# Conditioned mixture of experts, LSTM and leaky recurrent scan over chunked tokens

A Trainium2 kernel in raw Bass, and a series of changes to it. Each change is traced through the code, then its result is given.

The sequence is cut into 32 chunks of 16 steps, and `rounds` walks rounds k from -3 to 33, each round holding several chunks at different stages: chunk k+3 enters and is routed, k+2 runs its ten feed-forward units, k+1 gets its gate inputs, k runs the LSTM, and k-1 and k-2 run the scan and the store. Each engine has its own instruction stream, all but the Sync engine's going through the same 16 steps `u`, and counting semaphores, whose targets come mostly from `Chunk.count`, order the streams against each other. The step tables `PIECES_AT` and `HALVES_AT` spread the matrix products over the steps, and `HID_AT` and `SUM_AT` place the work on their results. Most matrix products use fp16 high and low halves and add up in PSUM (`up_ps`, `tok_ps`, `gates_ps`, `scan_ps`), while most chunk data lies in slots chosen by `c.ring`, which is the chunk number modulo 2.

## The inputs

The reference program's inputs, by name, type and shape:

~~~text
x: float32 [8, 512, 256]
cond_1024: float32 [8, 256]
L0_cond_W1: float32 [256, 256]
L0_cond_b1: float32 [256]
L0_cond_W2: float32 [256, 256]
L0_cond_b2: float32 [256]
L1_cond_router_W: float32 [512, 8]
L1_cond_router_bias: float32 [8]
L1_cond_w1: float32 [256, 512]
L1_cond_w3: float32 [256, 512]
L1_cond_w2: float32 [512, 256]
L1_cond_W1e: float32 [8, 256, 256]
L1_cond_W2e: float32 [8, 256, 256]
L2_cond_Wx: float32 [256, 1024]
L2_cond_Wh: float32 [256, 1024]
L2_cond_b: float32 [1024]
L3_cond_W: float32 [256, 512]
L3_cond_b: float32 [256]
L3_cond_alpha: float32 [256]
~~~

## The kernel

This version passes the check below. Parts that the changes do not touch are left out, as marked.

~~~python
from contextlib import ExitStack
import numpy as np
import concourse.bass as bass
from concourse import mybir
F32, F16, BF16, U32 = mybir.dt.float32, mybir.dt.float16, mybir.dt.bfloat16, mybir.dt.uint32
ALU = mybir.AluOpType
ACT = mybir.ActivationFunctionType
B, T, D = 8, 512, 256
P = 128
KD = D // P
STEPS = 16
TOK = STEPS * B
CHUNKS = T // STEPS
HS, HE, E = 512, 256, 8
GATES = 4 * KD
SCALE = 256.0
SHARED = 2
UNITS = SHARED + E
PIECES = [("up", q, n) for q in range(SHARED) for n in range(4)]
for q in range(UNITS):
    PIECES += [("down", q, n) for n in range(2)]
    if q + 2 < UNITS:
        PIECES += [("up", q + 2, n) for n in range(2)]
PIECES_AT = [3, 3, 2, 3, 3, 3, 3, 2, 3, 3, 3, 3, 3, 3, 2, 2]
HALVES_AT = [0] * 3 + [1] * 10 + [2] * 3
assert len(PIECES_AT) == len(HALVES_AT) == STEPS
assert sum(PIECES_AT) == len(PIECES) and sum(HALVES_AT) == 2 * GATES
LAG = 2
Z, Z_LOW, SUM_TURN, X2, X2_SPLIT = 0, 1, 0, 1, 2
X_TURN, X1, X1_SPLIT, ROUTER, LOGITS, POW, ROUTING = 1, 2, 3, 3, 4, 5, 6
Y, Y_TURN, Y_STORE = (4, 6), 7, 8
def step_after(kind, q):
    last = max(n for n, p in enumerate(PIECES) if p[:2] == (kind, q))
    return next(u for u in range(STEPS) if last < sum(PIECES_AT[:u + 1])) + 1
GLU_AT = [step_after("up", q) for q in range(SHARED)]
HID_AT = [step_after("up", q) + (q < SHARED) for q in range(UNITS)]
SUM_AT = [step_after("down", q) for q in range(UNITS)]
class Chunk:
    def __init__(self, i, c):
        self.i, self.c = i, c
    def __add__(self, n):
        return Chunk(self.i, self.c + n)
    @property
    def ring(self):
        return self.c % 2
    def count(self, per_chunk, more=0):
        n = self.c * per_chunk + more
        return n if self.i is None else self.i * (2 * per_chunk) + n
    def pairs(self, per_pair, more=0):
        n = self.c // 2 * per_pair + more
        return n if self.i is None else self.i * per_pair + n
    def real(self):
        return self.i is not None or 0 <= self.c < CHUNKS
def wait(eng, sem, count):
    if not isinstance(count, int) or count > 0:
        eng.wait_ge(sem, count)
def scan_at(k, u):
    return (k + -1, u - LAG) if u >= LAG else (k + -2, u + STEPS - LAG)
def rounds(eng, round_):
    looped = (CHUNKS - 5) // 2
    for k in range(-3, 2):
        round_(Chunk(None, k))
    with eng.Fori(0, looped) as i:
        round_(Chunk(i, 2))
        round_(Chunk(i, 3))
    for k in range(2 + 2 * looped, CHUNKS + 2):
        round_(Chunk(None, k))
def build(nc, x, cond, L0_W1, L0_b1, L0_W2, L0_b2, router_W, router_b, w1, w3, w2, W1e, W2e,
          Wx, Wh, lstm_b, L3_W, L3_b, L3_alpha, out):
    with ExitStack() as ctx:
        def sb(name, shape, dt=F32):
            return ctx.enter_context(nc.sbuf_tensor(name, shape, dt))
        def pb(name, shape):
            return ctx.enter_context(nc.psum_tensor(name, shape, F32))
        def sem(name):
            return ctx.enter_context(nc.semaphore(name))
# ... lines 77 to 96 left out
        def pair(name, shape):
            return sb(name + "_hi", shape, F16), sb(name + "_lo", shape, F16)
# ... lines 99 to 104 left out
        NB = 4 * D + D
# ... lines 106 to 116 left out
        sig = sb("sig", [P, 2, KD, B])
        hid_gate = sb("hid_gate", [P, KD, B])
        two_plus_gate = sb("two_plus_gate", [P, KD, B])
        cond_logits = sb("cond_logits", [P, E])
        x_in = sb("x_in", [P, 2, D])
        x1T = sb("x1T", [P, 2, KD, TOK])
        x2T = sb("x2T", [P, 2, KD, TOK])
        x1_p, x2_p, z_p = pair("x1", [P, 2, KD, TOK]), pair("x2", [P, KD, TOK]), pair("z", [P, KD, TOK])
        gate_tanh = sb("gate_tanh", [P, 2, 2 * TOK])
        glu_tmp = sb("glu_tmp", [P, SHARED, 2 * TOK])
        hid = sb("hid", [P, 2, 2 * TOK])
        hid_p = pair("hid", [P, 2, 2 * TOK])
        moe_sum = sb("moe_sum", [P, D])
        neg_logits = sb("neg_logits", [P, E])
        exp_neg = sb("exp_neg", [P, E])
        exp_plus = sb("exp_plus", [P, E])
        scores = sb("scores", [P, E])
        biased = sb("biased", [P, E])
        best = sb("best", [P, E])
# ... lines 136 to 149 left out
        HB = KD * B
# ... lines 151 to 181 left out
        bias_chain = sem("bias_chain")
        x_turned, x1_ready = sem("x_turned"), sem("x1_ready")
        x1_high, x1_low, x2_high, x2_low = sem("x1_high"), sem("x1_low"), sem("x2_high"), sem("x2_low")
        router_done, logits_ready, exp_ready = sem("router_done"), sem("logits_ready"), sem("exp_ready")
        route = sem("route")
        up_done = sem("up_done")
        tanh_ready, glu_half = sem("tanh_ready"), sem("glu_half")
        gelu_done = sem("gelu_done")
        hid_ready = sem("hid_ready")
        shared_ready = sem("shared_ready")
        down_done, sum_done = sem("down_done"), sem("sum_done")
        sum_turned, x2_ready = sem("sum_turned"), sem("x2_ready")
        gates_done, gates_act = sem("gates_done"), sem("gates_act")
        parts_done, cell_done, tanh_done = sem("parts_done"), sem("cell_done"), sem("tanh_done")
        hi_ready, lo_ready = sem("hi_ready"), sem("lo_ready")
        h2_ready = sem("h2_ready")
        z_ready, z_split = sem("z_ready"), sem("z_split")
        s_done, s_sig, s_gated, s_pre_done = sem("s_done"), sem("s_sig"), sem("s_gated"), sem("s_pre_done")
        s_hi_ready, s_lo_ready, leaked_ready = sem("s_hi_ready"), sem("s_lo_ready"), sem("leaked_ready")
        s_hist_ready = sem("s_hist_ready")
        y_ready, y_turned, y_out_ready = sem("y_ready"), sem("y_turned"), sem("y_out_ready")
        W_GATE = 16 * 8
        ROUTE = 14
        G = 3 * D
        SPLITS = [(w1_p, slice(None), w1_sb, SCALE, 0), (w3_p, slice(None), w3_sb, SCALE, 1),
                  (w2_p, slice(None), w2_sb, SCALE, 2), (W1e_p, slice(None), W1e_sb, SCALE, 3),
                  (W2e_p, slice(None), W2e_sb, SCALE, 4),
                  (Wx_p, slice(0, G), Wx_sb, SCALE, 5), (Wx_p, slice(G, 4 * D), Wx_sb, 2 * SCALE, 5),
                  (Wh_p, slice(0, G), Wh_sb, SCALE / 2, 6), (Wh_p, slice(G, 4 * D), Wh_sb, SCALE, 6)]
        LEAK_SPLITS = [(Ws_p, gates_ps[0]), (Wz_p, gates_ps[1])]
        MOE_SPLITS = 5
        def wait_hid(eng, c, q):
            if 0 <= q < SHARED:
                wait(eng, shared_ready, c.count(SHARED, q + 1))
            else:
                wait(eng, hid_ready, c.count(E, q + 1 - (SHARED if q > 0 else 0)))
        block = ctx.enter_context(nc.Block())
        @block.sync
        def _(sp):
            def load(dst, src, s):
                sp.dma_start(dst, src).then_inc(s, 16)
            def load_x(c):
                wait(sp, x_turned, c.count(1, -1))
                src = x[:, bass.ds(c.count(STEPS), STEPS), :]
                sp.dma_start(x_in[:, c.ring, :], src).then_inc(x_here[c.ring], 16)
            load(cond_sb[:, :], cond, w_gate)
            load(gateW1[:, :, :], L0_W1.rearrange("(o p) i -> p o i", p=P), w_gate)
            load(gateW2[:, :, :], L0_W2.rearrange("(o p) i -> p o i", p=P), w_gate)
            load_x(Chunk(None, 0))
            load(w1_sb[:, :, :], w1.rearrange("(k p) n -> p k n", p=P), w_here[0])
            load(w3_sb[:, :, :], w3.rearrange("(k p) n -> p k n", p=P), w_here[1])
            load(w2_sb[:, :, :], w2.rearrange("(k p) n -> p k n", p=P), w_here[2])
            load(W1e_sb[:, :, :], W1e.rearrange("e (k p) n -> p (e k) n", p=P), w_here[3])
            load(W2e_sb[:, :, :], W2e.rearrange("e (k p) n -> p (e k) n", p=P), w_here[4])
            load_x(Chunk(None, 1))
            load(leakW[:, :, :], L3_W.rearrange("(o p) i -> p o i", p=P), w_leak)
            load(Wx_sb[:, :, :], Wx.rearrange("(k p) n -> p k n", p=P), w_here[5])
            load(Wh_sb[:, :, :], Wh.rearrange("(k p) n -> p k n", p=P), w_here[6])
            def round_(k):
                if k.i is not None or k.c >= -1:
                    if (k + 3).real():
                        load_x(k + 3)
                done = k + -2
                if done.real():
                    wait(sp, y_out_ready, done.count(1, 1))
                    dst = out[:, bass.ds(done.count(STEPS), STEPS), :]
                    sp.dma_start(dst, y_out[:, done.ring, :]).then_inc(y_stored[done.ring], 16)
            rounds(sp, round_)
            for r in range(2):
                sp.wait_ge(y_stored[r], 16 * CHUNKS // 2)
        @block.gpsimd
        def _(pool):
            pool.memset(ident[:, :], 0.0).then_inc(consts, 1)
            pool.wait_ge(consts, 1)
            pool.affine_select(out=ident[:, :], in_=ident[:, :], compare_op=ALU.not_equal, fill=1.0,
# ... lines 257 to 265 left out
            pool.wait_ge(hi_ready, 1)
            pool.wait_ge(s_hi_ready, 1)
            pool.tensor_tensor(h_lo[:, 0], cond2[:, :, :], h_hi[:, 0], ALU.subtract).then_inc(lo_ready, 1)
            pool.tensor_tensor(s_lo[:, 0], condT[:, :, :], s_hi[:, 0], ALU.subtract).then_inc(s_lo_ready, 1)
            pool.tensor_tensor(leaked[:, :, :], condT[:, :, :], leak[:, :, :], ALU.mult).then_inc(leaked_ready, 1)
            links = [0]
            def link(ins):
                links[0] += 1
                ins.then_inc(bias_chain, 1)
                pool.wait_ge(bias_chain, links[0])
            pool.wait_ge(w_bias, 16 * 6)
            for cols, factor in ((slice(0, G), SCALE), (slice(G, 4 * D), 2 * SCALE), (slice(4 * D, NB), SCALE)):
                link(pool.tensor_scalar(bias_row[:, cols], bias_row[:, cols], factor, None, ALU.mult))
            link(pool.tensor_copy(bias_1[:, :], bias_row[:, :]))
            link(pool.tensor_tensor(bias_r1[:, :], bias_row[:, :], bias_1[:, :], ALU.subtract))
            link(pool.tensor_copy(bias_2[:, :], bias_r1[:, :]))
            link(pool.tensor_tensor(bias_r2[:, :], bias_r1[:, :], bias_2[:, :], ALU.subtract))
            for row, part in ((0, bias_1), (32, bias_2), (64, bias_r2)):
                link(pool.tensor_copy(bias_parts[row:row + 1, :], part[row:row + 1, :]))
            assert links[0] == BIAS_STEPS
            def round_(k):
                lstm, moe, done, pre, fin = k, k + 2, k + -2, k + 3, k + 1
                for u in range(STEPS):
                    scan, v = scan_at(k, u)
                    if u == X2_SPLIT and fin.real():
                        pool.wait_ge(x2_high, fin.count(1, 1))
                        pool.tensor_tensor(x2_p[1][:, :, :], x2T[:, fin.ring], x2_p[0][:, :, :], ALU.subtract)\
                            .then_inc(x2_low, 1)
                    if u == X1_SPLIT and pre.real():
                        pool.wait_ge(x1_high, pre.count(1, 1))
                        pool.tensor_tensor(x1_p[1][:, pre.ring], x1T[:, pre.ring], x1_p[0][:, pre.ring],
                                           ALU.subtract).then_inc(x1_low, 1)
                    if u in HID_AT[:SHARED] and moe.real():
                        q = HID_AT.index(u)
                        pool.wait_ge(glu_half, moe.count(2 * SHARED, 2 * q + 2))
                        pool.tensor_tensor(hid_p[1][:, q % 2, :], hid[:, q % 2, :], hid_p[0][:, q % 2, :],
                                           ALU.subtract).then_inc(shared_ready, 1)
                    if u == POW and pre.real():
                        pool.wait_ge(logits_ready, pre.count(1, 1))
                        pool.tensor_tensor(exp_neg[:, :], euler[:, :], neg_logits[:, :], ALU.pow)\
                            .then_inc(exp_ready, 1)
                    if u in Y and done.real():
                        h = Y.index(u)
                        wait(pool, y_turned, done.count(1))
                        pool.wait_ge(s_hist_ready, done.count(STEPS, STEPS))
                        pool.tensor_tensor(y[:, h].rearrange("p b t -> p t b"), z[:, done.ring, h],
                                           s_hist[:, done.ring, h], ALU.add).then_inc(y_ready, 1)
                    if lstm.real():
                        pool.wait_ge(h2_ready, lstm.count(STEPS, u + 1))
                        pool.tensor_tensor(h_lo[:, (u + 1) % 2], h2[:, lstm.ring, :, u, :], h_hi[:, (u + 1) % 2],
                                           ALU.subtract).then_inc(lo_ready, 1)
                    if scan.real():
                        pool.wait_ge(s_hist_ready, scan.count(STEPS, v + 1))
                        pool.tensor_tensor(s_lo[:, (v + 1) % 2], s_hist[:, scan.ring, :, v, :],
                                           s_hi[:, (v + 1) % 2], ALU.subtract).then_inc(s_lo_ready, 1)
                        pool.tensor_tensor(leaked[:, :, :], s_hist[:, scan.ring, :, v, :], leak[:, :, :],
                                           ALU.mult).then_inc(leaked_ready, 1)
            rounds(pool, round_)
        @block.scalar
        def _(act):
            def load(dst, src, s):
                act.dma_start(dst, src).then_inc(s, 16)
# ... lines 328 to 335 left out
            for n in range(2):
                act.wait_ge(gate_chain, GC_PRE[n])
                act.activation(sig[:, n], pre[:, n], ACT.Tanh, scale=0.5).then_inc(act_ready, 1)
            def high(dst, src, factor):
                act.activation(dst, src, ACT.Copy, scale=factor).then_inc(w_high, 1)
            def moe_weights():
                for (hi, _), cols, src, factor, n in SPLITS[:MOE_SPLITS]:
                    act.wait_ge(w_here[n], 16)
                    high(hi[:, :, cols], src[:, :, cols], factor)
            def scan_weights():
                for (hi, _), cols, src, factor, n in SPLITS[MOE_SPLITS:]:
                    act.wait_ge(w_here[n], 16)
                    high(hi[:, :, cols], src[:, :, cols], factor)
                act.wait_ge(ps_ready, PR_LEAK)
                for (hi, _), ps in LEAK_SPLITS:
                    high(hi[:, :, :].rearrange("p k n -> p (k n)"),
                         ps[:, 0:4, :].rearrange("p a n -> p (a n)"), SCALE)
            def activate(c, u):
                for q in range(UNITS):
                    if not c.real() or (GLU_AT + HID_AT[SHARED:])[q] != u:
                        continue
                    act.wait_ge(up_done, c.count(UNITS, q + 1))
                    a = up_ps[q % 2][:, 0:2, :].rearrange("p a n -> p (a n)")
                    if q < SHARED:
                        act.activation(gate_tanh[:, q, :], a, ACT.Tanh, scale=0.5 / SCALE)\
                           .then_inc(tanh_ready, 1)
                    else:
                        act.wait_ge(down_done, c.count(UNITS, q - 1))
                        act.activation(hid_p[0][:, q % 2, :], a, ACT.Gelu, scale=1.0 / SCALE)
                        act.activation(hid[:, q % 2, :], a, ACT.Gelu, scale=1.0 / SCALE)\
                           .then_inc(gelu_done, 1)
            def round_(k):
                lstm, moe, done, fin, pre = k, k + 2, k + -2, k + 1, k + 3
                if k.i is None and k.c == -2:
                    moe_weights()
                if k.i is None and k.c == -1:
                    scan_weights()
                for u in range(STEPS):
                    scan, v = scan_at(k, u)
                    activate(moe, u)
                    activate(fin, u + STEPS)
                    if u == Y_STORE and done.real():
                        act.wait_ge(y_turned, done.count(1, 1))
                        wait(act, y_stored[done.ring], done.pairs(16))
                        act.activation(y_out[:, done.ring, :],
                                       gates_ps[fin.ring][:, 6:8, :].rearrange("p a n -> p (a n)"),
                                       ACT.Copy).then_inc(y_out_ready, 1)
                    if u == X2_SPLIT and fin.real():
                        act.wait_ge(x2_ready, fin.count(1, 1))
                        act.activation(x2_p[0][:, :, :], x2T[:, fin.ring], ACT.Copy).then_inc(x2_high, 1)
                    if u == X1_SPLIT and pre.real():
                        act.wait_ge(x1_ready, pre.count(1, 1))
                        act.activation(x1_p[0][:, pre.ring], x1T[:, pre.ring], ACT.Copy).then_inc(x1_high, 1)
                    if lstm.real():
                        act.wait_ge(gates_done, lstm.count(STEPS, u + 1))
                        act.activation(cell_gates[:, u % 2, 0:4 * HB].rearrange("p (j b) -> p j b", b=B),
                                       gates_ps[lstm.ring][:, :, u * B:(u + 1) * B], ACT.Tanh,
                                       scale=0.5 / SCALE).then_inc(gates_act, 1)
                        act.wait_ge(cell_done, lstm.count(STEPS, u + 1))
                        act.activation(tanh_c[:, :], cell_gates[:, (u + 1) % 2, 4 * HB:5 * HB], ACT.Tanh,
                                       scale=0.5).then_inc(tanh_done, 1)
                    if scan.real():
                        act.wait_ge(s_done, scan.count(STEPS, v + 1))
                        act.activation(s_gate[:, :, :], scan_ps[:, 0:KD, v * B:(v + 1) * B], ACT.Tanh,
                                       scale=0.5 / SCALE).then_inc(s_sig, 1)
                        act.wait_ge(s_pre_done, scan.count(STEPS, v + 1))
                        act.activation(s_hi[:, (v + 1) % 2], s_pre[:, :, :], ACT.Tanh).then_inc(s_hi_ready, 1)
                        act.activation(s_hist[:, scan.ring, :, v, :], s_pre[:, :, :], ACT.Tanh)\
                           .then_inc(s_hist_ready, 1)
            rounds(act, round_)
        @block.vector
        def _(dve):
            links = [0]
            def link(ins):
                links[0] += 1
                ins.then_inc(chain, 1)
                dve.wait_ge(chain, links[0])
# ... lines 413 to 416 left out
            dve.tensor_copy(h_hi[:, 0], cond2[:, :, :]).then_inc(hi_ready, 1)
            dve.tensor_copy(s_hi[:, 0], condT[:, :, :]).then_inc(s_hi_ready, 1)
            link(dve.tensor_copy(vecs[:, :], tok_ps[:, HB:HB + 3 * KD]))
            link(dve.tensor_scalar(keep[:, :], vecs[:, 2 * KD:3 * KD], -1.0, 1.0, ALU.mult, ALU.add))
# ... lines 421 to 445 left out
            def low(dst, src, factor, hi):
                highs[0] += 1
                dve.wait_ge(w_high, highs[0])
                dve.scalar_tensor_tensor(out=dst, in0=src, scalar=factor, in1=hi, op0=ALU.mult,
                                         op1=ALU.subtract).then_inc(w_low, 1)
            def moe_weights():
                for (hi, lo), cols, src, factor, n in SPLITS[:MOE_SPLITS]:
                    dve.wait_ge(w_here[n], 16)
                    low(lo[:, :, cols], src[:, :, cols], factor, hi[:, :, cols])
            def scan_weights():
                for (hi, lo), cols, src, factor, n in SPLITS[MOE_SPLITS:]:
                    dve.wait_ge(w_here[n], 16)
                    low(lo[:, :, cols], src[:, :, cols], factor, hi[:, :, cols])
                for (hi, lo), ps in LEAK_SPLITS:
                    low(lo[:, :, :].rearrange("p k n -> p (k n)"), ps[:, 0:4, :].rearrange("p a n -> p (a n)"),
                        SCALE, hi[:, :, :].rearrange("p k n -> p (k n)"))
            def routed(c, n, ins):
                ins.then_inc(route, 1)
                dve.wait_ge(route, c.count(ROUTE, n + 1))
            def routing(c, u):
                if u == LOGITS:
                    dve.wait_ge(router_done, c.count(1, 1))
                    dve.scalar_tensor_tensor(out=neg_logits[:, :], in0=gates_ps[c.ring][:, 4, 0:E], scalar=-1.0,
                                             in1=cond_logits[:, :], op0=ALU.mult, op1=ALU.subtract)\
                       .then_inc(logits_ready, 1)
                if u == ROUTING:
                    dve.wait_ge(exp_ready, c.count(1, 1))
# ... lines 473 to 497 left out
                if u == ROUTING + 6:
                    routed(c, 11, dve.scalar_tensor_tensor(out=norm[:, :], in0=denom[:, :], scalar=1e-9,
                                                           in1=recip[:, :], op0=ALU.is_gt, op1=ALU.mult))
                    dve.tensor_scalar(evened[:, :], chosen[:, :], even[:, 0:1], None, ALU.mult).then_inc(route, 1)
                if u == ROUTING + 7:
                    dve.wait_ge(route, c.count(ROUTE, 13))
# ... lines 504 to 506 left out
            def sum_unit(c, q):
                dve.wait_ge(down_done, c.count(UNITS, q + 1))
                got = tok_ps[:, 0:D]
                if q == 0:
                    ins = dve.tensor_copy(moe_sum[:, :], got)
                elif q < SHARED:
                    dve.wait_ge(sum_done, c.count(UNITS, q))
                    ins = dve.tensor_tensor(moe_sum[:, :], got, moe_sum[:, :], ALU.add)
                else:
                    if q == SHARED:
                        dve.wait_ge(route, c.count(ROUTE, ROUTE))
                    dve.wait_ge(sum_done, c.count(UNITS, q))
                    ins = dve.scalar_tensor_tensor(out=moe_sum[:, :], in0=got,
                                                   scalar=combine[:, c.ring, q - SHARED:q - SHARED + 1],
                                                   in1=moe_sum[:, :], op0=ALU.mult, op1=ALU.add)
                ins.then_inc(sum_done, 1)
            def hid_unit(c, q):
                hi, lo = hid_p[0][:, q % 2, :], hid_p[1][:, q % 2, :]
                if q < SHARED:
                    dve.wait_ge(glu_half, c.count(2 * SHARED, 2 * q + 1))
                    for to in (hi, hid[:, q % 2, :]):
                        ins = dve.scalar_tensor_tensor(out=to, in0=glu_tmp[:, q, :], scalar=0.5 / SCALE ** 2,
                                                       in1=up_ps[q % 2][:, 2:4, :].rearrange("p a n -> p (a n)"),
                                                       op0=ALU.mult, op1=ALU.mult)
                    ins.then_inc(glu_half, 1)
                else:
                    dve.wait_ge(gelu_done, c.count(E, q - SHARED + 1))
                    dve.tensor_tensor(lo, hid[:, q % 2, :], hi, ALU.subtract).then_inc(hid_ready, 1)
            def glu_unit(c, q):
                dve.wait_ge(tanh_ready, c.count(SHARED, q + 1))
                dve.scalar_tensor_tensor(out=glu_tmp[:, q, :], in0=gate_tanh[:, q, :], scalar=1.0,
                                         in1=up_ps[q % 2][:, 0:2, :].rearrange("p a n -> p (a n)"),
                                         op0=ALU.add, op1=ALU.mult).then_inc(glu_half, 1)
            def moe_step(c, u):
                if c.real():
                    for q in range(UNITS):
                        if SUM_AT[q] == u:
                            sum_unit(c, q)
                    for q in range(UNITS):
                        if HID_AT[q] == u:
                            hid_unit(c, q)
                    for q in range(SHARED):
                        if GLU_AT[q] == u:
                            glu_unit(c, q)
            def enter(c, u):
                if u == X1:
                    dve.wait_ge(x_turned, c.count(1, 1))
                    wait(dve, x2_ready, c.count(1, -1))
                    for h in range(KD):
                        ins = dve.tensor_tensor(x1T[:, c.ring, h].rearrange("p (t b) -> p t b", b=B),
                                                gates_ps[c.ring][:, 4 + h, :].rearrange("p (b t) -> p t b", b=B),
                                                two_plus_gate[:, h].unsqueeze(1).broadcast_to([P, STEPS, B]),
                                                ALU.mult)
                    ins.then_inc(x1_ready, 1)
                routing(c, u)
            def round_(k):
                lstm, last, moe, fin, pre = k, k + -1, k + 2, k + 1, k + 3
                if k.i is None and k.c == -2:
                    moe_weights()
                if k.i is None and k.c == -1:
                    scan_weights()
                for u in range(STEPS):
                    scan, v = scan_at(k, u)
                    moe_step(fin, u + STEPS)
                    if u == Z and last.real():
                        dve.wait_ge(h2_ready, last.count(STEPS, STEPS))
                        for to in (z_p[0][:, :, :], z[:, last.ring].rearrange("p k t b -> p k (t b)")):
                            ins = dve.scalar_tensor_tensor(
                                out=to.rearrange("p k n -> p (k n)"),
                                in0=h2[:, last.ring].rearrange("p k t b -> p (k t b)"), scalar=0.5,
                                in1=x2T[:, last.ring].rearrange("p k n -> p (k n)"), op0=ALU.mult, op1=ALU.add)
                        ins.then_inc(z_ready, 1)
                    if u == Z_LOW and last.real():
                        dve.wait_ge(z_ready, last.count(1, 1))
                        dve.tensor_tensor(z_p[1][:, :, :], z[:, last.ring].rearrange("p k t b -> p k (t b)"),
                                          z_p[0][:, :, :], ALU.subtract).then_inc(z_split, 1)
                    if u == X2 and fin.real():
                        dve.wait_ge(sum_turned, fin.count(1, 1))
                        dve.scalar_tensor_tensor(out=x2T[:, fin.ring].rearrange("p k n -> p (k n)"),
                                                 in0=gates_ps[fin.ring][:, 0:2, :].rearrange("p a n -> p (a n)"),
                                                 scalar=1.0 / (3.0 * SCALE),
                                                 in1=x1T[:, fin.ring].rearrange("p k n -> p (k n)"),
                                                 op0=ALU.mult, op1=ALU.add).then_inc(x2_ready, 1)
                    moe_step(moe, u)
                    if pre.real():
                        enter(pre, u)
                    if lstm.real():
                        now, then = cell_gates[:, u % 2], cell_gates[:, (u + 1) % 2]
                        dve.wait_ge(gates_act, lstm.count(STEPS, u + 1))
                        dve.scalar_tensor_tensor(out=parts[:, :], in0=now[:, 0:2 * HB], scalar=1.0,
                                                 in1=now[:, 3 * HB:5 * HB], op0=ALU.add, op1=ALU.mult)\
                           .then_inc(parts_done, 1)
                        dve.wait_ge(parts_done, lstm.count(STEPS, u + 1))
                        dve.scalar_tensor_tensor(out=then[:, 4 * HB:5 * HB], in0=parts[:, HB:2 * HB], scalar=0.5,
                                                 in1=parts[:, 0:HB], op0=ALU.mult, op1=ALU.add)\
                           .then_inc(cell_done, 1)
                        dve.wait_ge(tanh_done, lstm.count(STEPS, u + 1))
                        o = now[:, 2 * HB:3 * HB].rearrange("p (k b) -> p k b", b=B)
                        tc = tanh_c[:, :].rearrange("p (k b) -> p k b", b=B)
                        dve.scalar_tensor_tensor(out=h_hi[:, (u + 1) % 2], in0=o, scalar=1.0, in1=tc,
                                                 op0=ALU.add, op1=ALU.mult).then_inc(hi_ready, 1)
                        dve.scalar_tensor_tensor(out=h2[:, lstm.ring, :, u, :], in0=o, scalar=1.0, in1=tc,
                                                 op0=ALU.add, op1=ALU.mult).then_inc(h2_ready, 1)
                    if scan.real():
                        dve.wait_ge(s_sig, scan.count(STEPS, v + 1))
                        dve.scalar_tensor_tensor(out=gated[:, :, :], in0=s_gate[:, :, :], scalar=1.0,
                                                 in1=z[:, scan.ring, :, v, :], op0=ALU.add, op1=ALU.mult)\
                           .then_inc(s_gated, 1)
                        dve.wait_ge(s_gated, scan.count(STEPS, v + 1))
                        dve.wait_ge(leaked_ready, scan.count(STEPS, v + 1))
                        dve.scalar_tensor_tensor(out=s_pre[:, :, :], in0=gated[:, :, :], scalar=0.5,
                                                 in1=leaked[:, :, :], op0=ALU.mult, op1=ALU.add)\
                           .then_inc(s_pre_done, 1)
            rounds(dve, round_)
        @block.tensor
        def _(pe):
# ... lines 623 to 654 left out
            def add(to, w, a, start=False):
                return mm(to, w, a, start=start, stop=True, skip_group_check=True)
            def add_split(to, W, a, start=False):
                add(to, W[0], a[0], start=start)
                add(to, W[1], a[0])
                return add(to, W[0], a[1])
            def gate_inputs(c, u):
                turned, stored = c + 2, c + -3
                if u == HALVES_AT.index(1):
                    if c.i is None and c.c == 0:
                        pe.wait_ge(bias_chain, BIAS_STEPS)
                        pe.wait_ge(w_low, len(SPLITS) + len(LEAK_SPLITS))
                    pe.wait_ge(x2_low, c.count(1, 1))
                ps = gates_ps[c.ring]
                for half in range(sum(HALVES_AT[:u]), sum(HALVES_AT[:u + 1])):
                    j, k = half // 2, half % 2
                    tile = slice(P * j, P * (j + 1))
                    if half == GATES and turned.real():
                        pe.wait_ge(logits_ready, turned.count(1, 1))
                    if half == GATES and stored.real():
                        pe.wait_ge(y_out_ready, stored.count(1, 1))
                    if k == 0:
                        add(ps[:, j, :], bias_parts[:, tile], ones[:, :], start=(j % 4 == 0))
                    add_split(ps[:, j, :], [w[:, k, tile] for w in Wx_p], [x[:, k] for x in x2_p])
            def scan_inputs(c):
                pe.wait_ge(z_split, c.count(1, 1))
                wait(pe, s_sig, c.count(STEPS))
                for o in range(KD):
                    tile = slice(P * o, P * (o + 1))
                    add(scan_ps[:, o, :], bias_parts[:, 4 * D + P * o:4 * D + P * (o + 1)], ones[:, :],
                        start=(o == 0))
                    for k in range(KD):
                        add_split(scan_ps[:, o, :], [w[:, k, tile] for w in Wz_p], [x[:, k] for x in z_p])
            def recurrent(sums, tiles, W, hi, lo, hi_sem, lo_sem, count, done):
                W_hi, W_lo = W
                pe.wait_ge(hi_sem, count)
                for j in range(tiles):
                    for k in range(KD):
                        add(sums(j), W_hi[:, k, P * j:P * (j + 1)], hi[:, k, :])
                        add(sums(j), W_lo[:, k, P * j:P * (j + 1)], hi[:, k, :])
                pe.wait_ge(lo_sem, count)
                for j in range(tiles):
                    for k in range(KD):
                        ins = add(sums(j), W_hi[:, k, P * j:P * (j + 1)], lo[:, k, :])
                ins.then_inc(done, 1)
            def up(c, q, part):
                ps = up_ps[q % 2]
                if part == 0:
# ... lines 703 to 705 left out
                    if c.i is None and c.c == 0:
                        pe.wait_ge(w_low, 2 if q < SHARED else 4)
                for k in range(KD):
                    if q < SHARED:
                        at = 2 * P * q + P * (part % 2)
                        W = [w[:, k, at:at + P] for w in (w1_p, w3_p)[part // 2]]
                    else:
                        W = [w[:, KD * (q - SHARED) + k, P * part:P * (part + 1)] for w in W1e_p]
# ... lines 714 to 716 left out
            def down(c, q, part):
                if part == 0:
                    wait_hid(pe, c, q)
                    wait(pe, sum_done, c.count(UNITS, q))
                    if c.i is None and c.c == 0:
                        pe.wait_ge(w_low, 3 if q < SHARED else 5)
                W = [w[:, 2 * q + part, :] for w in w2_p] if q < SHARED else \
                    [w[:, 2 * (q - SHARED) + part, :] for w in W2e_p]
                ins = add_split(tok_ps[:, 0:D], [h[:, q % 2, TOK * part:TOK * (part + 1)] for h in hid_p], W,
                                start=(part == 0))
                if part == 1:
                    ins.then_inc(down_done, 1)
            def piece(c, u, n):
                if c.real() and n < PIECES_AT[u]:
                    kind, q, part = PIECES[sum(PIECES_AT[:u]) + n]
                    (up if kind == "up" else down)(c, q, part)
            def round_(k):
                lstm, last, moe, fin, done, pre = k, k + -1, k + 2, k + 1, k + -2, k + 3
                spare = gates_ps[fin.ring]
                for u in range(STEPS):
                    scan, v = scan_at(k, u)
                    if lstm.real():
                        ps = gates_ps[lstm.ring]
                        recurrent(lambda j: ps[:, j, u * B:(u + 1) * B], GATES, Wh_p, h_hi[:, u % 2],
                                  h_lo[:, u % 2], hi_ready, lo_ready, lstm.count(STEPS, u + 1), gates_done)
                    piece(moe, u, 0)
                    if u == LAG and last.real():
                        scan_inputs(last)
                    if scan.real():
                        recurrent(lambda j: scan_ps[:, j, v * B:(v + 1) * B], KD, Ws_p, s_hi[:, v % 2],
                                  s_lo[:, v % 2], s_hi_ready, s_lo_ready, scan.count(STEPS, v + 1), s_done)
                    if u == SUM_TURN and fin.real():
                        pe.wait_ge(sum_done, fin.count(UNITS, UNITS))
                        for h in range(KD):
                            ins = pe.transpose(spare[:, h, :], moe_sum[:, P * h:P * (h + 1)], ident[:, :])
                        ins.then_inc(sum_turned, 1)
                    if u == X_TURN and pre.real():
                        pe.wait_ge(x_here[pre.ring], pre.pairs(16, 16))
                        for h in range(KD):
                            ins = pe.transpose(spare[:, 4 + h, :], x_in[:, pre.ring, P * h:P * (h + 1)], ident[:, :])
                        ins.then_inc(x_turned, 1)
                    if u == ROUTER and pre.real():
                        pe.wait_ge(x1_ready, pre.count(1, 1))
                        for h in range(KD):
                            ins = mm(spare[:, 4, 0:E], x1T[:, pre.ring, h], routerW[:, h, :],
                                     start=(h == 0), stop=(h == KD - 1))
                        ins.then_inc(router_done, 1)
                    if u == Y_TURN and done.real():
                        pe.wait_ge(y_ready, done.count(KD, KD))
                        if pre.real():
                            pe.wait_ge(logits_ready, pre.count(1, 1))
                        for h in range(KD):
                            ins = pe.transpose(spare[:, 6 + h, :], y[:, h].rearrange("p b t -> p (b t)"), ident[:, :])
                        ins.then_inc(y_turned, 1)
                    if fin.real():
                        gate_inputs(fin, u)
                    for n in range(1, PIECES_AT[u]):
                        piece(moe, u, n)
            rounds(pe, round_)
PR_COND, PR_TURNED, PR_GATE, PR_LEAK = 1, 2, (3, 4), 5
CH_STATE = 5
GC_COND = 2 + KD
GC_PRE = (GC_COND + KD, GC_COND + KD + 2 + KD)
BIAS_STEPS = 10
GC_HID = GC_COND + KD + 2
_NAMES = ["x", "cond_1024", "L0_cond_W1", "L0_cond_b1", "L0_cond_W2", "L0_cond_b2", "L1_cond_router_W",
          "L1_cond_router_bias", "L1_cond_w1", "L1_cond_w3", "L1_cond_w2", "L1_cond_W1e", "L1_cond_W2e",
          "L2_cond_Wx", "L2_cond_Wh", "L2_cond_b", "L3_cond_W", "L3_cond_b", "L3_cond_alpha"]
def kernel(**inputs):
    import concourse.bacc as bacc
    from concourse.bass_utils import run_bass_kernel_spmd
    nc = bacc.Bacc("TRN2", target_bir_lowering=False, num_devices=1)
    arrays, args = {}, []
    for name in _NAMES:
        a = np.ascontiguousarray(inputs[name])
        arrays[name + "_dram"] = a
        args.append(nc.dram_tensor(name + "_dram", a.shape, mybir.dt.from_np(a.dtype), kind="ExternalInput").ap())
    out = nc.dram_tensor("out_dram", (B, T, D), F32, kind="ExternalOutput").ap()
    build(nc, *args, out)
    return run_bass_kernel_spmd(nc, [arrays], core_ids=[0]).results[0]["out_dram"]
~~~

## The check

Each version is built for the chip and then run in the instruction-level simulator with its race detector on. The run must end, and the outputs must be finite and agree with the reference within bounds. A version can fail by a data race (a PSUM bank conflict among them), a semaphore race, a deadlock, NaN or inf, wrong values, a read of memory that it has not written, or a refusal by the build. The simulator fills memory that was never written with NaN and refuses most reads of bytes that still belong to an earlier tile.

## Change 1, to the kernel above

~~~diff
--- before.py
+++ after.py
@@ -21,8 +21,8 @@
     PIECES += [("down", q, n) for n in range(2)]
     if q + 2 < UNITS:
         PIECES += [("up", q + 2, n) for n in range(2)]
-PIECES_AT = [3, 3, 2, 3, 3, 3, 3, 2, 3, 3, 3, 3, 3, 3, 2, 2]
-HALVES_AT = [0] * 3 + [1] * 10 + [2] * 3
+PIECES_AT = [4, 3, 2, 3, 3, 3, 3, 2, 3, 3, 3, 3, 3, 2, 2, 2]
+HALVES_AT = [0] * 4 + [1] * 8 + [2] * 4
 assert len(PIECES_AT) == len(HALVES_AT) == STEPS
 assert sum(PIECES_AT) == len(PIECES) and sum(HALVES_AT) == 2 * GATES
 LAG = 2
@@ -32,8 +32,7 @@
 def step_after(kind, q):
     last = max(n for n, p in enumerate(PIECES) if p[:2] == (kind, q))
     return next(u for u in range(STEPS) if last < sum(PIECES_AT[:u + 1])) + 1
-GLU_AT = [step_after("up", q) for q in range(SHARED)]
-HID_AT = [step_after("up", q) + (q < SHARED) for q in range(UNITS)]
+HID_AT = [step_after("up", q) for q in range(UNITS)]
 SUM_AT = [step_after("down", q) for q in range(UNITS)]
 class Chunk:
     def __init__(self, i, c):
@@ -123,7 +122,7 @@
         x2T = sb("x2T", [P, 2, KD, TOK])
         x1_p, x2_p, z_p = pair("x1", [P, 2, KD, TOK]), pair("x2", [P, KD, TOK]), pair("z", [P, KD, TOK])
         gate_tanh = sb("gate_tanh", [P, 2, 2 * TOK])
-        glu_tmp = sb("glu_tmp", [P, SHARED, 2 * TOK])
+        glu_tmp = sb("glu_tmp", [P, 2 * TOK])
         hid = sb("hid", [P, 2, 2 * TOK])
         hid_p = pair("hid", [P, 2, 2 * TOK])
         moe_sum = sb("moe_sum", [P, D])
@@ -188,7 +187,6 @@
         tanh_ready, glu_half = sem("tanh_ready"), sem("glu_half")
         gelu_done = sem("gelu_done")
         hid_ready = sem("hid_ready")
-        shared_ready = sem("shared_ready")
         down_done, sum_done = sem("down_done"), sem("sum_done")
         sum_turned, x2_ready = sem("sum_turned"), sem("x2_ready")
         gates_done, gates_act = sem("gates_done"), sem("gates_act")
@@ -211,10 +209,7 @@
         LEAK_SPLITS = [(Ws_p, gates_ps[0]), (Wz_p, gates_ps[1])]
         MOE_SPLITS = 5
         def wait_hid(eng, c, q):
-            if 0 <= q < SHARED:
-                wait(eng, shared_ready, c.count(SHARED, q + 1))
-            else:
-                wait(eng, hid_ready, c.count(E, q + 1 - (SHARED if q > 0 else 0)))
+            wait(eng, hid_ready, c.count(UNITS, q + 1))
         block = ctx.enter_context(nc.Block())
         @block.sync
         def _(sp):
@@ -284,7 +279,7 @@
                 link(pool.tensor_copy(bias_parts[row:row + 1, :], part[row:row + 1, :]))
             assert links[0] == BIAS_STEPS
             def round_(k):
-                lstm, moe, done, pre, fin = k, k + 2, k + -2, k + 3, k + 1
+                lstm, done, pre, fin = k, k + -2, k + 3, k + 1
                 for u in range(STEPS):
                     scan, v = scan_at(k, u)
                     if u == X2_SPLIT and fin.real():
@@ -295,11 +290,6 @@
                         pool.wait_ge(x1_high, pre.count(1, 1))
                         pool.tensor_tensor(x1_p[1][:, pre.ring], x1T[:, pre.ring], x1_p[0][:, pre.ring],
                                            ALU.subtract).then_inc(x1_low, 1)
-                    if u in HID_AT[:SHARED] and moe.real():
-                        q = HID_AT.index(u)
-                        pool.wait_ge(glu_half, moe.count(2 * SHARED, 2 * q + 2))
-                        pool.tensor_tensor(hid_p[1][:, q % 2, :], hid[:, q % 2, :], hid_p[0][:, q % 2, :],
-                                           ALU.subtract).then_inc(shared_ready, 1)
                     if u == POW and pre.real():
                         pool.wait_ge(logits_ready, pre.count(1, 1))
                         pool.tensor_tensor(exp_neg[:, :], euler[:, :], neg_logits[:, :], ALU.pow)\
@@ -352,7 +342,7 @@
                          ps[:, 0:4, :].rearrange("p a n -> p (a n)"), SCALE)
             def activate(c, u):
                 for q in range(UNITS):
-                    if not c.real() or (GLU_AT + HID_AT[SHARED:])[q] != u:
+                    if not c.real() or HID_AT[q] != u:
                         continue
                     act.wait_ge(up_done, c.count(UNITS, q + 1))
                     a = up_ps[q % 2][:, 0:2, :].rearrange("p a n -> p (a n)")
@@ -523,20 +513,21 @@
             def hid_unit(c, q):
                 hi, lo = hid_p[0][:, q % 2, :], hid_p[1][:, q % 2, :]
                 if q < SHARED:
+                    dve.wait_ge(tanh_ready, c.count(SHARED, q + 1))
+                    ps = up_ps[q % 2]
+                    dve.scalar_tensor_tensor(out=glu_tmp[:, :], in0=gate_tanh[:, q, :], scalar=1.0,
+                                             in1=ps[:, 0:2, :].rearrange("p a n -> p (a n)"),
+                                             op0=ALU.add, op1=ALU.mult).then_inc(glu_half, 1)
                     dve.wait_ge(glu_half, c.count(2 * SHARED, 2 * q + 1))
                     for to in (hi, hid[:, q % 2, :]):
-                        ins = dve.scalar_tensor_tensor(out=to, in0=glu_tmp[:, q, :], scalar=0.5 / SCALE ** 2,
-                                                       in1=up_ps[q % 2][:, 2:4, :].rearrange("p a n -> p (a n)"),
+                        ins = dve.scalar_tensor_tensor(out=to, in0=glu_tmp[:, :], scalar=0.5 / SCALE ** 2,
+                                                       in1=ps[:, 2:4, :].rearrange("p a n -> p (a n)"),
                                                        op0=ALU.mult, op1=ALU.mult)
                     ins.then_inc(glu_half, 1)
+                    dve.wait_ge(glu_half, c.count(2 * SHARED, 2 * q + 2))
                 else:
                     dve.wait_ge(gelu_done, c.count(E, q - SHARED + 1))
-                    dve.tensor_tensor(lo, hid[:, q % 2, :], hi, ALU.subtract).then_inc(hid_ready, 1)
-            def glu_unit(c, q):
-                dve.wait_ge(tanh_ready, c.count(SHARED, q + 1))
-                dve.scalar_tensor_tensor(out=glu_tmp[:, q, :], in0=gate_tanh[:, q, :], scalar=1.0,
-                                         in1=up_ps[q % 2][:, 0:2, :].rearrange("p a n -> p (a n)"),
-                                         op0=ALU.add, op1=ALU.mult).then_inc(glu_half, 1)
+                dve.tensor_tensor(lo, hid[:, q % 2, :], hi, ALU.subtract).then_inc(hid_ready, 1)
             def moe_step(c, u):
                 if c.real():
                     for q in range(UNITS):
@@ -545,13 +536,9 @@
                     for q in range(UNITS):
                         if HID_AT[q] == u:
                             hid_unit(c, q)
-                    for q in range(SHARED):
-                        if GLU_AT[q] == u:
-                            glu_unit(c, q)
             def enter(c, u):
                 if u == X1:
                     dve.wait_ge(x_turned, c.count(1, 1))
-                    wait(dve, x2_ready, c.count(1, -1))
                     for h in range(KD):
                         ins = dve.tensor_tensor(x1T[:, c.ring, h].rearrange("p (t b) -> p t b", b=B),
                                                 gates_ps[c.ring][:, 4 + h, :].rearrange("p (b t) -> p t b", b=B),
~~~

The change folds the shared units' gating and low-half split into the Vector engine's `hid_unit`, replaces `shared_ready` with `hid_ready`, makes `glu_tmp` a single buffer, retunes the step tables and drops a wait on `x2_ready`. Two things are to be checked: whether `hid_ready` rises once per unit in the order `wait_hid` counts, and whether `x1T[:, c.ring]` is rewritten only after its last read.

`HID_AT` becomes [1, 3, 4, 6, 7, 9, 10, 11, 13, 14], and both branches of `hid_unit` end in the one `.then_inc(hid_ready, 1)`. Units go in rising order inside one round, so unit q of chunk c brings the count to 10c+q+1, which is `c.count(UNITS, q + 1)`. The `down` pieces start in Tensor steps 2, 4, 5, 6, 8, 9, 11, 12, 14 and 15, never before their unit's `HID_AT` step and always behind that step's LSTM products, so no circle forms. The wait for `2 * q + 2` ends unit 0's reads of `glu_tmp` before unit 1 writes it.

Chunk k+3 takes the `x1T` slot of chunk k+1. The router's read ends in `router_done`, awaited at `LOGITS`. The Scalar copy precedes GpSimd's `x1_low` subtraction. By the Trainium skill's GPSIMD page each core finishes its share before its next instruction, so `exp_ready`, awaited at `ROUTING`, covers both. The last read, at `X2` = 1, is followed on the Vector queue by unit 0's `hid_unit`, where the Vector engine waits for `glu_half` counts of its own later instructions, and these waits cover the read before `X1` = 2 writes.

Verdict: it passes the check.

Result: the version passed the check.

## Change 2, on top of change 1

~~~diff
--- before.py
+++ after.py
@@ -26,8 +26,8 @@
 assert len(PIECES_AT) == len(HALVES_AT) == STEPS
 assert sum(PIECES_AT) == len(PIECES) and sum(HALVES_AT) == 2 * GATES
 LAG = 2
-Z, Z_LOW, SUM_TURN, X2, X2_SPLIT = 0, 1, 0, 1, 2
-X_TURN, X1, X1_SPLIT, ROUTER, LOGITS, POW, ROUTING = 1, 2, 3, 3, 4, 5, 6
+Z, Z_LOW, SUM_TURN, X2, X2_SPLIT = 0, 1, 1, 2, 3
+X_TURN, X1, X1_SPLIT, ROUTER, LOGITS, POW, ROUTING = 3, 4, 5, 5, 6, 7, 8
 Y, Y_TURN, Y_STORE = (4, 6), 7, 8
 def step_after(kind, q):
     last = max(n for n, p in enumerate(PIECES) if p[:2] == (kind, q))
~~~

The change moves the steps from `SUM_TURN` to `X2_SPLIT` one later and those from `X_TURN` to `ROUTING` two later, leaving `Z`, `Z_LOW` and the `Y` steps alone. Two things are to be checked: whether `x2_low` can arrive when `gate_inputs` waits for it at its first half, and whether routing fits in the round, so that `combine` is complete before `sum_unit` reads it.

`HALVES_AT.index(1)` is 4, so the Tensor engine waits for `x2_low` inside step 4. The chain to it is `sum_turned` from Tensor step 1, `x2_ready` from the Vector engine at step 2, then `x2_high` from the Scalar engine and `x2_low` from GpSimd at step 3. Each of the last three stands ahead of the LSTM lines of its step, and what precedes it needs Tensor work from step 3 or earlier, all issued before the wait. `x2_low` therefore arrives.

Routing starts from `x_turned` at step 3 and `x1_ready` at step 4. The router product follows at step 5, `logits_ready` at 6, `exp_ready` at 7 and the `ROUTING` stages from 8. The stage `ROUTING + 7` falls on step 15, inside `range(STEPS)`. The chunk's experts are summed in the next round, and `sum_unit` first waits on `dve.wait_ge(route, c.count(ROUTE, ROUTE))`. The last of those sums, `SUM_AT` 16, runs at step 0 two rounds on, before that round's routing reuses the `combine` slot at step 15.

`X1` = 4 still follows `X2` = 2 on the Vector queue, and unit 1's `glu_half` waits in `hid_unit` at step 3 lie between them and cover the read, so `x1T` is read before it is rewritten.

Verdict: it passes the check.

Result: the version passed the check.

## Change 3, on top of change 2

~~~diff
--- before.py
+++ after.py
@@ -27,12 +27,13 @@
 assert sum(PIECES_AT) == len(PIECES) and sum(HALVES_AT) == 2 * GATES
 LAG = 2
 Z, Z_LOW, SUM_TURN, X2, X2_SPLIT = 0, 1, 1, 2, 3
-X_TURN, X1, X1_SPLIT, ROUTER, LOGITS, POW, ROUTING = 3, 4, 5, 5, 6, 7, 8
-Y, Y_TURN, Y_STORE = (4, 6), 7, 8
+X_TURN, X1, X1_SPLIT, ROUTER, LOGITS, POW, ROUTING = 2, 3, 4, 4, 5, 6, 7
+Y, Y_TURN, Y_STORE = (5, 7), 8, 9
 def step_after(kind, q):
     last = max(n for n, p in enumerate(PIECES) if p[:2] == (kind, q))
     return next(u for u in range(STEPS) if last < sum(PIECES_AT[:u + 1])) + 1
-HID_AT = [step_after("up", q) for q in range(UNITS)]
+GLU_AT = [step_after("up", q) for q in range(SHARED)]
+HID_AT = [step_after("up", q) + (q <= SHARED) for q in range(UNITS)]
 SUM_AT = [step_after("down", q) for q in range(UNITS)]
 class Chunk:
     def __init__(self, i, c):
~~~

The change moves the steps from `X_TURN` to `ROUTING` one earlier and the `Y` steps one later, defines `GLU_AT`, and adds a step to `HID_AT` for units 0 to `SHARED`. Two things are to be checked: whether `hid_ready` can reach each count `down` and `up` wait for without a circular wait, and whether `y_turned` follows `logits_ready` on the bank they share in `gates_ps`.

`HID_AT` becomes [2, 4, 5, 6, 7, 9, 10, 11, 13, 14], and `activate` and `moe_step` both read it, so activation and split move together; no line reads `GLU_AT`. The `up` pieces of units 0, 1 and 2 end in Tensor steps 0, 2 and 3. Their `down` pieces 8, 12 and 16 stand in steps 2, 4 and 5, behind that step's LSTM products. The Scalar and Vector work for the unit stands ahead of the LSTM lines of the same step and needs only Tensor work of earlier steps. `hid_ready` thus reaches each count without a circle, and `up` of units 2, 3 and 4 follows those `down` waits in piece order.

Rows 4 to 7 of `gates_ps` are 128 fp32 each, one 2 KiB bank. The router writes row 4 at step 4, and the Vector engine reads it at `LOGITS` = 5. At `Y_TURN` = 8 the Tensor engine first waits for `logits_ready` with `pre.count(1, 1)`, so its transposes into rows 6 and 7 come after that read. `y_ready` is given by GpSimd at steps 5 and 7, and the Scalar engine stores at step 9. Half 8 of the gate inputs, in step 12, waits for `y_out_ready`.

Verdict: it passes the check.

Result: the version passed the check.

## Change 4, on top of change 2

~~~diff
--- before.py
+++ after.py
@@ -726,39 +726,39 @@
                         ps = gates_ps[lstm.ring]
                         recurrent(lambda j: ps[:, j, u * B:(u + 1) * B], GATES, Wh_p, h_hi[:, u % 2],
                                   h_lo[:, u % 2], hi_ready, lo_ready, lstm.count(STEPS, u + 1), gates_done)
+                    if u == 0 and scan.real():
+                        scan_inputs(scan)
                     piece(moe, u, 0)
-                    if u == LAG and last.real():
-                        scan_inputs(last)
                     if scan.real():
-                        recurrent(lambda j: scan_ps[:, j, v * B:(v + 1) * B], KD, Ws_p, s_hi[:, v % 2],
-                                  s_lo[:, v % 2], s_hi_ready, s_lo_ready, scan.count(STEPS, v + 1), s_done)
-                    if u == SUM_TURN and fin.real():
+                        recurrent(lambda j: scan_ps[:, j, u * B:(u + 1) * B], KD, Ws_p, s_hi[:, u % 2],
+                                  s_lo[:, u % 2], s_hi_ready, s_lo_ready, scan.count(STEPS, u + 1), s_done)
+                    if u == 0 and fin.real():
                         pe.wait_ge(sum_done, fin.count(UNITS, UNITS))
                         for h in range(KD):
                             ins = pe.transpose(spare[:, h, :], moe_sum[:, P * h:P * (h + 1)], ident[:, :])
                         ins.then_inc(sum_turned, 1)
-                    if u == X_TURN and pre.real():
+                    if u == 1 and done.real():
+                        pe.wait_ge(y_ready, done.count(KD, KD))
+                        for h in range(KD):
+                            ins = pe.transpose(spare[:, 6 + h, :], y[:, h].rearrange("p b t -> p (b t)"), ident[:, :])
+                        ins.then_inc(y_turned, 1)
+                    if u == 2 and pre.real():
                         pe.wait_ge(x_here[pre.ring], pre.pairs(16, 16))
+                        if done.real():
+                            pe.wait_ge(y_out_ready, done.count(1, 1))
                         for h in range(KD):
                             ins = pe.transpose(spare[:, 4 + h, :], x_in[:, pre.ring, P * h:P * (h + 1)], ident[:, :])
                         ins.then_inc(x_turned, 1)
-                    if u == ROUTER and pre.real():
+                    if u == 4 and pre.real():
                         pe.wait_ge(x1_ready, pre.count(1, 1))
                         for h in range(KD):
                             ins = mm(spare[:, 4, 0:E], x1T[:, pre.ring, h], routerW[:, h, :],
                                      start=(h == 0), stop=(h == KD - 1))
                         ins.then_inc(router_done, 1)
-                    if u == Y_TURN and done.real():
-                        pe.wait_ge(y_ready, done.count(KD, KD))
-                        if pre.real():
-                            pe.wait_ge(logits_ready, pre.count(1, 1))
-                        for h in range(KD):
-                            ins = pe.transpose(spare[:, 6 + h, :], y[:, h].rearrange("p b t -> p (b t)"), ident[:, :])
-                        ins.then_inc(y_turned, 1)
                     if fin.real():
                         gate_inputs(fin, u)
-                    for n in range(1, PIECES_AT[u]):
-                        piece(moe, u, n)
+                    piece(moe, u, 1)
+                    piece(moe, u, 2)
             rounds(pe, round_)
 PR_COND, PR_TURNED, PR_GATE, PR_LEAK = 1, 2, (3, 4), 5
 CH_STATE = 5
~~~

The change rewrites the Tensor engine's `round_` with literal steps, calls `scan_inputs(scan)` at step 0, indexes the scan by `u` instead of `v`, transposes `y` at step 1 and issues pieces 0 to 2. Two things are to be checked: whether every piece counted in `PIECES_AT` is still issued, and whether the scan's chunk, columns and counts match those behind `s_done` and `s_hi_ready` on the other engines.

`PIECES_AT[0]` is 4 in the version it starts from, and the fourth piece is `("up", 0, 3)`. The new lines call `piece` with 0, 1 and 2 only, so part 3 of unit 0 is never issued. `activate` wants one `up_done` count per unit, and a shared unit is complete only with part 3, so that count is missing.

In round -2, chunk 0, units 1 and 2 bring `up_done` to 2 by Tensor step 3. Unit 0 and unit 1 pass on 1 and 2; at step 4 the Scalar engine waits for 3 for unit 2. The Vector engine at step 4 waits in `hid_unit` for `gelu_done` 1, ahead of `enter`, which at `X1` = 4 gives `x1_ready` 2. The Tensor engine at `if u == 4 and pre.real():` waits for `x1_ready` 2. The next `up_done` is piece 15 of step 5, behind that wait.

The scan is a second fault: in round 1, step 2, the Tensor engine asks for `s_hi_ready` 3 with 1 given, while the Scalar engine waits for `s_done` 1. `scan.real()` is first true in round 1, so the circle of round -2 is met first.

Verdict: it deadlocks.

Result: the version deadlocked.

~~~text
DeadlockException: Deadlock detected!
simulate(): machine quiescent with 34 timeline(s) still parked — deadlock:
  core 0 I-1068: parked on SemWait { wait: SyncWait { sync_type: semaphore, id: 133, ant_name: Some("up_done"), wait_mode: sem_ge_imm, wait_value: Some(3), wait_reg: None }, receive_overhead_ns: 4 }
  core 0 I-181: parked on SemWait { wait: SyncWait { sync_type: semaphore, id: 125, ant_name: Some("x1_high"), wait_mode: sem_ge_imm, wait_value: Some(2), wait_reg: None }, receive_overhead_ns: 35 }
  core 0 I-183: parked on DeviceAcquire { device: Engine { engine: Pool, component: WAIT_STAGE }, role: OTHER, parts: DeviceParts { mask: 65535, mode: 0 } }
  core 0 I-185: parked on DeviceAcquire { device: Engine { engine: Pool, component: WAIT_STAGE }, role: OTHER, parts: DeviceParts { mask: 65535, mode: 0 } }
[cut]
~~~
